# A change to a kernel

A Trainium2 kernel in raw Bass for eight cores. Each change is traced through the code before it is run; then its result is given, and at the end why.

## The inputs

From the reference program:

~~~python
kernel_name = 'mk_sandwich_d1_jaxref_1024_47e4a7'
def setup_inputs(seed: int = 0):
    np.random.seed(seed)
    _w = jnp.asarray
    def _L0_attn_setup():
        import jax, jax.numpy as jnp
        import numpy as np
        DIM = 1024
        HEADS = 16
        DIM_HEAD = 64
        B, S = (4, 2048)
        key = jax.random.key(seed)
        ks = jax.random.split(key, 6)
        sd = 1.0 / np.sqrt(DIM)
        return {'latents': jax.random.normal(ks[0], (B, S, DIM), dtype=jnp.float32), 'ln_gamma': jnp.ones((DIM,), dtype=jnp.float32), 'ln_beta': jnp.zeros((DIM,), dtype=jnp.float32), 'Wq': jax.random.normal(ks[1], (DIM, HEADS * DIM_HEAD), dtype=jnp.float32) * sd, 'Wk': jax.random.normal(ks[2], (DIM, HEADS * DIM_HEAD), dtype=jnp.float32) * sd, 'Wv': jax.random.normal(ks[3], (DIM, HEADS * DIM_HEAD), dtype=jnp.float32) * sd, 'Wo': jax.random.normal(ks[4], (HEADS * DIM_HEAD, DIM), dtype=jnp.float32) * sd}
    _L0_attn_in = _L0_attn_setup()
    def _L0_ffn_setup():
        import jax, jax.numpy as jnp
        import numpy as np
        DIM = 1024
        def _reference_tuple_inner(x, W_r, W_k, W_v, mu_r, mu_k):
            B, T, C = x.shape
            x_prev = jnp.concatenate([jnp.zeros((B, 1, C), x.dtype), x[:, :-1, :]], axis=1)
            xr = mu_r * x + (1.0 - mu_r) * x_prev
            xk = mu_k * x + (1.0 - mu_k) * x_prev
            r = jax.nn.sigmoid(jnp.einsum('btc,dc->btd', xr, W_r))
            k = jnp.einsum('btc,dc->btd', xk, W_k)
            k_act = jnp.square(jax.nn.relu(k))
            out = r * jnp.einsum('btc,dc->btd', k_act, W_v)
            new_state = x[:, -1, :]
            return (out, new_state)
        key = jax.random.key(seed)
        ks = jax.random.split(key, 6)
        B, T, C = (8, 2048, DIM)
        x = jax.random.normal(ks[0], (B, T, C), dtype=jnp.float32)
        s = 1.0 / np.sqrt(C)
        W_r = jax.random.uniform(ks[1], (C, C), jnp.float32, -s, s)
        W_k = jax.random.uniform(ks[2], (C, C), jnp.float32, -s, s)
        W_v = jax.random.uniform(ks[3], (C, C), jnp.float32, -s, s)
        mu_r = jax.random.uniform(ks[4], (C,), jnp.float32)
        mu_k = jax.random.uniform(ks[5], (C,), jnp.float32)
        return {'x': x, 'W_r': W_r, 'W_k': W_k, 'W_v': W_v, 'mu_r': mu_r, 'mu_k': mu_k}
    _L0_ffn_in = _L0_ffn_setup()
    _d = {
        "L0_attn_latents": _L0_attn_in["latents"],
        "L0_attn_ln_gamma": _L0_attn_in["ln_gamma"],
        "L0_attn_ln_beta": _L0_attn_in["ln_beta"],
        "L0_attn_Wq": _L0_attn_in["Wq"],
        "L0_attn_Wk": _L0_attn_in["Wk"],
        "L0_attn_Wv": _L0_attn_in["Wv"],
        "L0_attn_Wo": _L0_attn_in["Wo"],
        "L0_ffn_W_r": _L0_ffn_in["W_r"],
        "L0_ffn_W_k": _L0_ffn_in["W_k"],
        "L0_ffn_W_v": _L0_ffn_in["W_v"],
        "L0_ffn_mu_r": _L0_ffn_in["mu_r"],
        "L0_ffn_mu_k": _L0_ffn_in["mu_k"],
    }
    _x0 = _d["L0_attn_latents"]
    _d["L0_attn_latents"] = jax.random.normal(jax.random.fold_in(jax.random.key(seed), 1), (8, 4096, 1024), dtype=_x0.dtype)
    del _x0
    return _d
~~~

## The kernel

This version passes the check below. Parts that the changes do not touch are left out, as marked.

~~~python
import numpy as np
import concourse.bass as bass
import concourse.mybir as mybir
from concourse.bass_utils import run_bass_kernel_spmd
F32 = mybir.dt.float32
BF16 = mybir.dt.bfloat16
U8 = mybir.dt.uint8
AF = mybir.ActivationFunctionType
ALU = mybir.AluOpType
AX = mybir.AxisListType
EPS = 1e-5
S, D = 4096, 1024
CT = D // 128
NT = S // 128
NCH = S // 512
NP = 8
P1 = 2
PA = 4
P2 = NP - P1
NITEM = NP * 16
NB = NITEM * 8
NU = NITEM * 16
SC = 3
EB = 6
XR = 8
VLAG = 2
FB = 6
ATT_END = 8 * P1 * 16
NC = 9
TILE0 = [4 * c for c in range(8)] + [30]
NTILE = [4] * 7 + [2, 2]
MAIN_END = NB + 8
def tok(c):
    return 128 * NTILE[c]
def tile(c, t):
    return TILE0[c] + t
def chunk_end(c):
    return 52 if c == 0 else P1 * 16 + P2 * (TILE0[c] + NTILE[c]) // 2
def item_of(i):
    if i < P1 * 16:
        return i // 16, i % 16
    j = i - P1 * 16
    if j < 16:
        return P1 + j % 8 // 2, 2 * (j // 8) + j % 2
    if j < 24:
        return P1 + PA + j % 4 // 2, 2 * ((j - 16) // 4) + j % 2
    if j >= 14 * P2:
        return P1 + (j - 14 * P2) % P2, 14 + (j - 14 * P2) // P2
    return P1 + (j % (2 * P2)) // 2, 2 * (j // (2 * P2)) + j % 2
TAIL_BANKS = 6
LAG_O = 13
def make_groups():
    seq = []
    m = 2 * NCH
    pend = None
    def project(p, ch, is_q):
        nonlocal m, pend
        seq.append(("kq", p, ch, is_q, m))
        if pend is not None:
            seq.append(("nrm", pend))
        pend = m // 4 if m % 4 == 3 else None
        m += 1
    def finish(f):
        nonlocal pend
        seq.append(("nrm", pend))
        seq.append(("fin", f))
        pend = None
    for ch in range(NCH):
        for is_q in (0, 1):
            project(1, ch, is_q)
    finish(1)
    for f, p0, p1, v in ((2, P1, P1 + PA, "va"), (3, P1 + PA, NP, "vb")):
        for ch in range(NCH):
            for p in range(p0, p1):
                project(p, ch, 0)
            seq += [(v, ch, it) for it in range(4)]
        for ch in range(2):
            for p in range(p0, p1):
                project(p, ch, 1)
        finish(f)
    for f in range(4, 7):
        for ch in (2 * f - 6, 2 * f - 5):
            for p in range(P1, NP):
                project(p, ch, 1)
        finish(f)
    def tiles(kind, c):
        return [(kind, c, t, ec) for t in range(NTILE[c]) for ec in range(2)]
    def turns(c):
        return [("x", c, n) for n in range(4)]
    def keys(c):
        return [("k", c, f) for f in range(8)]
    seq += tiles("o", 0) + tiles("o", 1) + tiles("r", 0) + [("gap", 0, n) for n in range(6)]
    for c in range(1, 8):
        if c > 1:
            seq += tiles("o", c)
        v = tiles("v", c - 1)
        seq += keys(c - 1) + (v if c < 7 else v[:4] + turns(7) + v[4:])
        if c < 7:
            seq += tiles("r", c)
    seq += tiles("o", 8) + tiles("r", 7) + keys(7) + turns(8) + tiles("v", 7)
    seq += keys(8) + tiles("r", 8) + tiles("v", 8)
    g = 0
    b = FB
    flip = 0
    late = False
    groups, slots = [], {}
    for grp in seq:
        kind = grp[0]
        if kind == "o" and grp[2:] == (0, 0):
            b = max(b, 8 * chunk_end(grp[1]) + LAG_O)
        if kind == "vb":
            parts = (8,)
        elif kind == "r":
            parts = (4, 4)
        elif kind in ("k", "v"):
            parts = (3, 3, 2)
        elif kind in ("nrm", "fin", "x"):
            parts = (1,)
        elif kind == "gap":
            parts = (0,)
        else:
            parts = ((4, 4), (3, 3, 2))[flip]
            flip = 1 - flip
        if late or b + (6 if kind in ("o", "v", "r") else len(parts)) > NB + VLAG:
            late = True
        first = None if late else b
        if not late:
            done = 0
            for n in parts:
                if n:
                    slots.setdefault(b, []).append((g, done, done + n))
                done += n
                b += 1
        groups.append((None if kind == "gap" else g, first, None if late else b - 1) + grp)
        if kind != "gap":
            g += 1
    return groups, slots
GROUPS, SLOTS = make_groups()
REAL = [x for x in GROUPS if x[0] is not None]
KIND_OF = [x[3:] for x in REAL]
G_OF = {x[3:]: x[0] for x in REAL}
TAIL = min(x[0] for x in REAL if x[1] is None)
ENDS = {}
for _x in GROUPS:
    if _x[1] is not None:
        ENDS.setdefault(_x[2], []).append(_x)
LATE = [x for x in GROUPS if x[1] is None]
def bank_of(g):
    return 7 if g < TAIL else (g - TAIL) % TAIL_BANKS
EV_OF = []
_n = {"d": 0, "a": 0}
for _x in REAL:
    _acts = _x[3] in ("o", "k", "x")
    _who = "a" if _x[3] == "r" or (_x[1] is None and _acts) else "d"
    _n[_who] += 1
    EV_OF.append((_who, _n[_who]))
T_OF, T_KIND, T_COUNT = {}, [], []
for _x in REAL:
    if _x[3] in ("o", "v") and _x[6] == 0:
        T_OF[_x[3:6]] = len(T_KIND)
        T_KIND.append(_x[3:6])
        T_COUNT.append(sum(k[0] == _x[3] for k in T_KIND[(len(T_KIND) - 1) % 4::4]))
TH_AT = {}
for _x in REAL:
    if _x[3] == "r" and _x[1] is not None:
        TH_AT.setdefault(2 * _x[2] + 2, []).append(_x)
W_SEQ = []
_busy = [None, None]
_order = [("wo", 0), ("wr", 0)]
for _c in range(1, 7):
    _order += ([("wo", _c)] if _c > 1 else []) + [("wk", _c - 1), ("wv", _c - 1), ("wr", _c)]
for _n, (_name, _wc) in enumerate(_order + [("wk", 6)]):
    W_SEQ.append((_name, _wc, _n % 2, _busy[_n % 2]))
    _end = ("o", 1, 3, 1) if _n == 0 else (_name[1], _wc, NTILE[_wc] - 1, 1)
    _busy[_n % 2] = G_OF[("k", _wc, 7) if _name == "wk" else _end]
W_OF, _wn = {}, [0, 0]
for _name, _wc, _buf, _b in W_SEQ:
    _wn[_buf] += 1
    W_OF[(_name, _wc)] = (_buf, _wn[_buf])
W_TAIL = ("wo", "wv", "wr", "wk")
W_OF[("wo", 1)] = W_OF[("wo", 0)]
for _buf, _name in enumerate(W_TAIL):
    for _wc in (6, 7, 8):
        W_OF.setdefault((_name, _wc), (2 + _buf, 1))
NORM0 = [0, 4, 8, 18, 23, 26, 29, 32]
def norm_range(f):
    return NORM0[f], NORM0[f + 1]
def bias_range(f):
    return ((0, 1), (1, 1), (2, PA), (2 + PA, P2 - PA), (8, P2), (14, P2), (20, P2))[f]
def bias_of(i):
    pair, q = item_of(i)
    return pair if pair < P1 else P1 + P2 * (q // 4) + pair - P1
def fin_of(i):
    pair, q = item_of(i)
    if pair < P1:
        return pair
    return 3 + q // 4 if q >= 4 else 2 if pair < P1 + PA else 3
ITEM_OF_FIN = {}
for _i in range(NITEM):
    ITEM_OF_FIN.setdefault(fin_of(_i), _i)
FIN_AT = {i: f for f, i in ITEM_OF_FIN.items()}
FIN_ALL = ("fin", 6)
Q_N = {(0, ch): ch for ch in range(NCH)}
Q_M = [2 * ch + 1 for ch in range(NCH)]
for _x in REAL:
    if _x[3] == "kq" and _x[6]:
        Q_N[_x[4:6]] = len(Q_M)
        Q_M.append(_x[7])
XS_CH, XS_END, XS_USE = [], [], {}
for _x in REAL:
    if _x[3] in ("kq", "va", "vb") and not (_x[3] == "kq" and _x[4] < P1):
        if not XS_CH or XS_CH[-1] != _x[5 if _x[3] == "kq" else 4]:
            XS_CH.append(_x[5 if _x[3] == "kq" else 4])
            XS_END.append(None)
        XS_END[-1] = _x[0]
        XS_USE[_x[0]] = len(XS_CH) - 1
XS_FIRST = {min(g for g in XS_USE if XS_USE[g] == n): n for n in range(len(XS_CH))}
WQ_AT = [28, 29, 32, 33, 64, 65]
WF_AT = [m for m in range(34, 68) if m not in WQ_AT]
KV_END = G_OF[("vb", NCH - 1, 3)]
COST = {"sq": 0.45, "ksq": 0.45, "os": 1.1, "vs": 1.1, "B": 1.35, "C": 0.8, "C2": 1.4, "D": 0.9,
        "X": 1.75, "Y": 1.75, "Z": 0.3, "E": 1.1}
def pieces(grp):
    kind = grp[3]
    if kind == "kq":
        return [("sq", grp[7], grp[0])]
    if kind == "k":
        return [("ksq", grp[4], grp[5])]
    if kind in ("o", "v"):
        c, t, ec = grp[4:]
        out = [("os" if kind == "o" else "vs", c, t, ec)]
        if ec == 1:
            out += [(stage, c, t) for stage in (("B", "C", "C2", "D") if kind == "o" else ("E",))]
            if kind == "o" and t == NTILE[c] - 1 and c < 7:
                out += [("X", c, k) for k in range(0, CT, 2)]
        return out
    if kind == "r" and grp[4] < 7 and grp[5:] == (NTILE[grp[4]] - 1, 1):
        return [("Y", grp[4], k) for k in range(0, CT, 2)] + [("Z", grp[4], 0)]
    if kind == "x" and grp[5] == 3:
        first, then = ("X", "Y") if grp[4] == 7 else ("Y", "X")
        out = [(stage, grp[4], k) for stage in (first, then) for k in range(0, CT, 2)]
        return out + [("Z", 7, 0)] if grp[4] == 7 else out
    return []
DELAY = {"B": (("os", 1), 2), "C": (("B", None), 0), "C2": (("C", None), 0), "D": (("C2", None), 2),
         "E": (("vs", 1), 2)}
FIRST = {"os": "B", "C": "D", "vs": "E"}
TR_LAG = 5
ON_ACT = ("D", "E")
RANK = {"D": 0, "ksq": 0, "Y": 1, "X": 1, "Z": 1, "os": 2, "B": 2, "C": 2, "C2": 2, "vs": 3, "E": 3}
def plan_pieces():
    plan, mixes, queue, late = [], [], [], {}
    waiting = [x for x in GROUPS if x[1] is None]
    put = {}
    main_end = {x[3:]: x[2] for x in GROUPS}
    def at_batch(what):
        return put.get(what, 4 * NB)
    def may_go(what, b):
        kind, c, k = what[0:3]
        if kind == "X" and c < 7:
            return (c == 0 or at_batch(("Z", c - 1, 0)) <= b and main_end[("k", c - 1, 7)] <= b) and \
                at_batch(("D", c, NTILE[c] - 1)) + TR_LAG + tok(c) * 7 * (k + 2) // 2048 <= b
        if kind == "Z":
            return at_batch(("X", c, CT - 2)) <= b and at_batch(("Y", c, CT - 2)) <= b
        if kind in DELAY:
            (before, ec), delay = DELAY[kind]
            if at_batch((before, c, k) if ec is None else (before, c, k, ec)) + delay > b:
                return False
        i = tile(c, k) - 2
        return kind not in FIRST or i < 0 or any(
            (FIRST[kind], c2, i - TILE0[c2]) in put for c2 in range(NC) if 0 <= i - TILE0[c2] < NTILE[c2])
    def group_may_go(grp, b):
        kind, c, *rest = grp[3:]
        if kind == "o":
            needs = [] if b >= MAIN_END + 3 else [("none", 0, 0)]
        elif kind == "x":
            needs = [("D", c, NTILE[c] - 1)] + ([("Z", 7, 0)] if c == 8 else [("Z", 6, 0)])
        elif kind in ("r", "k"):
            needs = [("X" if kind == "r" else "Y", c, CT - 2)]
        else:
            needs = [("ksq", c, CT - 1)]
        if kind in ("o", "v") and T_OF[(kind, c, rest[0])] >= 4:
            was, c2, t2 = T_KIND[T_OF[(kind, c, rest[0])] - 4]
            needs.append(("D" if was == "o" else "E", c2, t2))
        return all(at_batch(what) < b - 1 for what in needs)
    b = 0
    while b < MAIN_END + 1 or waiting or mixes or queue:
        step = (b - 9) % 8 if 9 <= b < 9 + 8 * NITEM else 7
        room = 1.95 - (0.75, 1.1, 1.05, 1.05, 0.55, 0, 0, 0)[step]
        tail = b > MAIN_END
        here = GROUPS_AT.get(b, [])
        if tail and waiting and group_may_go(waiting[0], b):
            here = [waiting.pop(0)]
            late[here[0][3:]] = b
        now = []
        for grp in here:
            if grp[0] is not None and EV_OF[grp[0]][0] == "d":
                room -= 0.75
            for what in pieces(grp):
                if what[0] in ("sq", "ksq"):
                    now.append(what)
                    put[what] = b
                    room -= 0 if tail and what[0] in ON_ACT else COST[what[0]]
                elif what[0] in ("X", "Y", "Z"):
                    mixes.append(what)
                else:
                    queue.append(what)
        if tail:
            queue = sorted(queue + mixes, key=lambda what: RANK[what[0]])
            mixes = []
        for todo in (mixes, queue):
            skipped = set()
            for what in list(todo):
                cost = COST[what[0]]
                if tail:
                    cost = 0.3 if what[0] in ON_ACT else 1.2 if what[0] in "XY" else cost
                if what[0] in skipped or room < 0.6 * cost:
                    skipped.add(what[0])
                elif may_go(what, b):
                    room -= cost
                    put[what] = b
                    todo.remove(what)
                    now.append(what)
                else:
                    skipped.add(what[0])
        plan.append(now)
        b += 1
        assert b < 2 * NB
    return plan, late
GROUPS_AT = {}
for _x in GROUPS:
    if _x[2] is not None:
        GROUPS_AT.setdefault(_x[2], []).append(_x)
PLAN, LATE_AT = plan_pieces()
PLAN_AT = {what: b for b, now in enumerate(PLAN) for what in now}
ENDS_AT = {x[3:]: LATE_AT.get(x[3:], x[2]) for x in GROUPS}
GROUP_LATE = {LATE_AT[x[3:]]: x for x in LATE}
def on_act(what):
    return what[0] in ON_ACT and PLAN_AT[what] > MAIN_END
ACT_FROM = {kind: min(tile(*what[1:]) for what in PLAN_AT if what[0] == kind and on_act(what))
            for kind in ON_ACT}
def build_nc():
    nc = bass.Bass("TRN2", target_bir_lowering=False)
    x_h = nc.dram_tensor("x", [S, D], F32, kind="ExternalInput").ap()
    w1_h = nc.dram_tensor("w1", [128, CT * 512], F32, kind="ExternalInput").ap()
    w2a_h = nc.dram_tensor("w2a", [128, CT * 256], F32, kind="ExternalInput").ap()
    w2b_h = nc.dram_tensor("w2b", [128, CT * 2304], F32, kind="ExternalInput").ap()
    wf_h = {n: nc.dram_tensor(n, [128, CT * D], F32, kind="ExternalInput").ap()
            for n in ("wo", "wr", "wk", "wv")}
    gam_h = nc.dram_tensor("gamma", [128, CT], F32, kind="ExternalInput").ap()
    bet_h = nc.dram_tensor("beta", [128, CT], F32, kind="ExternalInput").ap()
    mur_h = nc.dram_tensor("mur", [128, CT], F32, kind="ExternalInput").ap()
    muk_h = nc.dram_tensor("muk", [128, CT], F32, kind="ExternalInput").ap()
    out_h = nc.dram_tensor("out", [S, D], F32, kind="ExternalOutput").ap()
    xt_hbm = nc.dram_tensor("xt_h", [NCH * 128, CT * 512], BF16, kind="Internal").ap()
    qt_hbm = nc.dram_tensor("qt_h", [NP * 128, S], BF16, kind="Internal").ap()
    attn_hbm = nc.dram_tensor("attn_h", [D, S], BF16, kind="Internal").ap()
    xn_hbm = nc.dram_tensor("xn_h", [S, D], BF16, kind="Internal").ap()
    wf_hbm = {n: nc.dram_tensor(n + "_b", [128, CT * D], BF16, kind="Internal").ap()
              for n in ("wo", "wr", "wk", "wv")}
    def sem(name):
        return nc.alloc_semaphore(name)
    def sems(name, n):
        return [sem(f"{name}{i}") for i in range(n)]
    d_x = sems("d_x", XR)
    d_w1 = sem("d_w1")
    d_w2a = sem("d_w2a")
    d_w2b = sem("d_w2b")
    d_wq = sems("d_wq", 3)
    d_wc = sem("d_wc")
    d_wb = sem("d_wb")
    d_xt = sem("d_xt")
    d_xs = sems("d_xs", 2)
# ... lines 373 to 428 left out
    fence = nc.alloc_sbuf_tensor("fence", [128, 212800], U8)
    base = 16512
    def at(name, cols, dtype, offset):
        return nc.alloc_sbuf_tensor_at(name, [128, cols], dtype, offset=base + offset)
# ... lines 433 to 438 left out
    w1_sb = at("w1_sb", CT * 512, BF16, 159744)
    wq_sb = [at(f"wq{i}_sb", 2 * D, BF16, o) for i, o in enumerate((155648, 176128, 147456))]
    exp_sb = at("exp_sb", EB * 1024, BF16, 180480)
    xall_sb = at("xall_sb", NCH * CT * 512, BF16, 32768)
# ... lines 443 to 449 left out
    wf_sb = [at(f"wf{i}_sb", CT * D, BF16, o) for i, o in
             enumerate((131072, 147456, 32768, 49152, 65536, 81920))]
    at3b_sb = at("at3b_sb", CT * 512, BF16, 98304)
    xkb_sb = at("xkb_sb", CT * 512, BF16, 106496)
    xnT_sb = at("xnT_sb", CT * 528, BF16, 163840)
    T_sb = [at(f"T{i}_sb", D, F32, o) for i, o in enumerate((172288, 24576, 28672, 176384))]
    o6 = 192768
    os_sb = at("os_sb", 512, F32, o6)
# ... lines 458 to 488 left out
    ps = nc.alloc_psum_tensor("ps", [128, 4096], F32)
# ... lines 490 to 494 left out
    def n_dma(i, k):
        return 16 * (i // k + 1)
    def bank(g, n=512):
        return ps[:, 512 * bank_of(g):512 * bank_of(g) + n]
    def x_chunk(ch, c, n0=0, n=512):
        o = (ch * CT + c) * 512 + n0
        return xall_sb[:, o:o + n]
    def k_at(p, c0, n):
        if p < P1:
            return k1_sb[:, p * S + c0:p * S + c0 + n]
        return k2_sb[:, (p - P1) * S + c0:(p - P1) * S + c0 + n]
    def v_at(p, kt, j):
        if p < P1:
            o = kt * P1 * 128 + p * 128 + 32 * j
            return v1_sb[:, o:o + 32]
        o = kt * P2 * 128 + (p - P1) * 128 + 32 * j
        return v2_sb[:, o:o + 32]
    def mix_k(c):
        return mix_sb if c < 7 else xkb_sb
    def at3(c):
        return at3_sb if c < 8 else at3b_sb
    def wait_emptied(e, g):
        who, n = EV_OF[g]
        e.wait_ge(s_fea if who == "a" else s_fev, n)
    def wait_normed(e, i):
        if i < ACT_FROM["D"]:
            e.wait_ge(s_xn, i + 1)
        else:
            e.wait_ge(s_xna, i + 1 - ACT_FROM["D"])
    def wait_last_norm(e, i):
        if i < ACT_FROM["E"]:
            e.wait_ge(s_n5, i + 1)
        else:
            e.wait_ge(s_n5a, i + 1 - ACT_FROM["E"])
    def wait_t_free(e, n):
        if n >= 4:
            kind, c, t = T_KIND[n - 4]
            if kind == "o":
                wait_normed(e, tile(c, t))
                e.wait_ge(d_x1w[n % 4], 16 * T_COUNT[n - 4])
            else:
                e.wait_ge(d_out[n % 4], 16 * T_COUNT[n - 4])
    def t_half(n, ec):
        return T_sb[n % 4][:, 512 * ec:512 * ec + 512]
    def qst_at(n):
        return qst_sb[:, (n % 3) * 512:(n % 3 + 1) * 512]
    def wait_qst_free(e, n):
        if n >= 3:
            e.wait_ge(d_qs[n % 3], n_dma(n - 3, 3))
            e.wait_ge(s_sq, Q_M[n - 3] + 1)
    def run_sync(e):
# ... lines 546 to 550 left out
        def q_load(i):
            p, q = item_of(i)
            n = Q_N[(p, q // 2)]
            e.wait_ge(d_qs[n % 3], n_dma(n, 3))
            if i >= 6:
                e.wait_ge(s_sct, 16 * (i - 5))
            e.dma_start(out=q_sb[:, (i % 6) * 256:(i % 6 + 1) * 256],
                        in_=qt_hbm[p * 128:(p + 1) * 128, q * 256:q * 256 + 256]
                        ).then_inc(d_q[i % 6], 16)
        def attn_store(i):
            p, q = item_of(i)
            e.wait_ge(s_att, i + 1)
            e.dma_start(out=attn_hbm[p * 128:(p + 1) * 128, q * 256:(q + 1) * 256],
                        in_=attb_sb[:, (i % 2) * 256:(i % 2 + 1) * 256]).then_inc(d_at[i % 2], 16)
        def xs_load(n):
            if n < 2:
                e.wait_ge(s_pv, NT)
            else:
                e.wait_ge(s_fmm, XS_END[n - 2] + 1)
            e.wait_ge(d_xt, 16 * NCH)
            ch = XS_CH[n]
            e.dma_start(out=xs_sb[n % 2][:], in_=xt_hbm[ch * 128:(ch + 1) * 128, :]
                        ).then_inc(d_xs[n % 2], 16)
# ... lines 574 to 587 left out
        def weight_load(b, n, k):
            name, wc, buf, before = W_SEQ[n]
            if k:
                e.wait_ge(s_sct, min(2 * b, NU))
            elif before is None:
                e.wait_ge(s_fmm, (KV_END if n == 0 else G_OF[FIN_ALL]) + 1)
                e.wait_ge(d_wb, 16 * 32)
            else:
                e.wait_ge(s_fmm, before + 1)
            e.dma_start(out=wf_sb[buf][:, k * D:(k + 1) * D],
                        in_=wf_hbm[name][:, k * D:(k + 1) * D]).then_inc(d_wl[buf], 16)
        def tail_weights(k):
            e.wait_ge(s_sct, NU)
            e.wait_ge(s_vs, NB)
            for n in range(CT):
                e.dma_start(out=wf_sb[2 + k][:, n * D:(n + 1) * D],
                            in_=wf_hbm[W_TAIL[k]][:, n * D:(n + 1) * D]).then_inc(d_wl[2 + k], 16)
        def transposes(c):
            for s in range(2):
                e.wait_ge(d_xn[s], 16 * (TILE0[c] + NTILE[c]) // 2)
            if c == 0:
                wait_emptied(e, G_OF[FIN_ALL])
            else:
                e.wait_ge(s_mix, c)
            for k in range(CT):
                t0 = 128 * TILE0[c]
                e.dma_start_transpose(out=xnT_sb[:, k * 528 + 16:k * 528 + 16 + tok(c)],
                                      in_=xn_hbm[t0:t0 + tok(c), k * 128:(k + 1) * 128]
                                      ).then_inc(d_tr[k], 16)
# ... lines 617 to 625 left out
        w_at = {}
        for n, (_, _, _, before) in enumerate(W_SEQ):
            b = ENDS_AT[KIND_OF[KV_END] if n == 0 else FIN_ALL] + 2 if before is None else \
                ENDS_AT[KIND_OF[before]] + 1
# ... lines 630 to 659 left out
        def rstd(i):
            e.wait_ge(s_stat, i + 1)
            sc = rs_sb[:, i % 4:i % 4 + 1]
            if i >= 4:
                e.wait_ge(s_xa, i - 3)
            e.activation(sc, mv_sb[:, 2 * (i % 4) + 1:2 * (i % 4) + 2], AF.Ln, scale=1.0 + EPS,
                         bias=ceps2_c)
            e.drain()
            e.activation(sc, sc, AF.Exp, scale=-0.5).then_inc(s_rstd, 1)
        def turned(ch, c):
            n = ch * CT + c
            if n == 0:
                e.wait_ge(d_wc, 64)
            e.wait_ge(s_tr, n + 1)
            e.activation(x_chunk(ch, c), ps[:, (n % 3) * 512:(n % 3 + 1) * 512], AF.Identity,
                         scale=gcol[:, c:c + 1], bias=bcol[:, c:c + 1]).then_inc(s_tev, 1)
        def key_or_query(ch, r):
            m = 2 * ch + r
            e.wait_ge(s_pq, m + 1)
            src = ps[:, (4 + r) * 512:(5 + r) * 512]
            if r == 0:
                dst = k_at(0, ch * 512, 512)
            else:
                wait_qst_free(e, ch)
                dst = qst_at(ch)
            e.activation(dst, src, AF.Copy).then_inc(s_pqe, 1)
        def value(ch, t):
            kt = 4 * ch + t
            e.wait_ge(s_pv, kt + 1)
            e.activation(v1_sb[:, kt * P1 * 128:(kt + 1) * P1 * 128],
                         ps[:, (6 + kt % 2) * 512:(6 + kt % 2) * 512 + P1 * 128],
                         AF.Copy).then_inc(s_pve, 1)
# ... lines 692 to 704 left out
        def gate(g, c, t, ec):
            if c >= 1 and t < NTILE[c - 1]:
                wait_emptied(e, G_OF[("v", c - 1, t, ec)])
            e.wait_ge(s_fmm, g + 1)
            e.activation(rt_sb[:, t * D + ec * 512:t * D + ec * 512 + 512], bank(g), AF.Tanh,
                         scale=0.5).then_inc(s_fea, 1)
# ... lines 711 to 784 left out
    def run_vector(e):
# ... lines 786 to 795 left out
        def norm_column(n, count):
            e.wait_ge(s_pn, count)
            return e.reduce_max(qm_sb[:, n:n + 1], ps[:, 3 * 512:4 * 512], axis=AX.X)
# ... lines 799 to 818 left out
        def fin_parts(p):
            n0, n1 = norm_range(p)
            e.drain()
            for j in range(4):
                op = e.tensor_scalar_mul(rf_sb[:, j:4 * (n1 - n0):4], qm_sb[:, n0:n1], msk_c[:, j:j + 1])
            op.then_inc(s_rf, 1)
        def most(dst, src, lo, n, r):
            return e.reduce_max(dst, src[:, lo:lo + n * r].rearrange("p (c r) -> p r c", r=r), axis=AX.X)
        def fin_max(f, src):
            if f < 2:
                return most(km_sb[:, 12:14], src, 0, NCH, 2)
            if f == 2:
                most(km_sb[:, 0:PA], src, 0, NCH, PA)
                return most(km_sb[:, P2:P2 + PA], src, NCH * PA, 2, PA)
            if f == 3:
                most(km_sb[:, PA:P2], src, 0, NCH, P2 - PA)
                return most(km_sb[:, P2 + PA:2 * P2], src, NCH * (P2 - PA), 2, P2 - PA)
            return most(km_sb[:, P2:2 * P2], src, 0, 2, P2)
        def fin_bias(f):
            k, n = bias_range(f)
            a = 12 if f < 2 else PA if f == 3 else 0
            b = 13 if f < 2 else a + P2
            e.drain()
            e.scalar_tensor_tensor(prod_sb[:, 0:n], km_sb[:, a:a + n], 1.0 / 64.0,
                                   km_sb[:, b:b + n], ALU.mult, ALU.mult).then_inc(s_prod, 1)
            e.wait_ge(s_root, f + 1)
            e.tensor_scalar_mul(bias_cols[:, k:k + n], root_sb[:, 0:n], -1.0).then_inc(s_bias, 1)
# ... lines 846 to 852 left out
        for a, b1 in (mur_c, muk_c):
            e.tensor_scalar(b1[:], a[:], -1.0, 1.0, ALU.mult, ALU.add)
        def emptied(grp):
            g, _, _, kind, *rest = grp
            if g is None or EV_OF[g][0] == "a":
                return
# ... lines 859 to 908 left out
        def half_stats(n, ec, i, k, eps, signal):
            e.drain()
            d = ln[i % 2]
            e.bn_stats(d["st"][k][:, 6 * ec:6 * ec + 6], t_half(n, ec))
            if ec == 1:
                e.drain()
                e.bn_aggr(d["mv"][k], d["st"][k])
                e.drain()
                e.tensor_scalar_add(d["ve"][k], d["mv"][k][:, 1:2], eps).then_inc(signal, 1)
        def normed(dst, src, i, k):
            d = ln[i % 2]
            return e.tensor_scalar(dst, src, d["mv"][k][:, 0:1], d["rs"][k], ALU.subtract, ALU.mult)
# ... lines 921 to 1052 left out
        for b in range(MAIN_END):
            step = (b - 9) % 8
            if 9 <= b < 9 + 8 * NITEM and step == 0:
                attention((b - 9) // 8, 0)
            for grp in ENDS.get(b, ()):
                emptied(grp)
            if 9 < b < 9 + 8 * NITEM and 1 <= step <= 4:
                attention((b - 9) // 8, step)
# ... lines 1061 to 1070 left out
        def turn(ch, c):
            n = ch * CT + c
            if n >= 3:
                e.wait_ge(s_tev, n - 2)
            for t in range(4):
                if c == 0:
                    e.wait_ge(s_xa, 4 * ch + t + 1)
                xo = ((4 * ch + t) % EB) * D + c * 128
                mm = e.matmul(ps[:, (n % 3) * 512 + t * 128:(n % 3) * 512 + t * 128 + 128],
                              xa_sb[:, xo:xo + 128], ident_sb[:], start=True, stop=True)
            mm.then_inc(s_tr, 1)
        def key_or_query(ch, r):
            e.wait_ge(s_tev, CT * (ch + 1))
            e.wait_ge(d_w1, 32)
            if ch >= 1:
                e.wait_ge(s_pqe, 2 * ch + r - 1)
            for c in range(CT):
                mm = e.matmul(ps[:, (4 + r) * 512:(5 + r) * 512],
                              w1_sb[:, r * D + c * 128:r * D + c * 128 + 128], x_chunk(ch, c),
                              start=(c == 0), stop=(c == CT - 1))
            mm.then_inc(s_pq, 1)
        def value(ch, t):
            kt = 4 * ch + t
            if kt >= 2:
                e.wait_ge(s_pve, kt - 1)
            for c in range(CT):
                o = 2 * D + c * P1 * 128
                mm = e.matmul(ps[:, (6 + kt % 2) * 512:(6 + kt % 2) * 512 + P1 * 128],
                              x_chunk(ch, c, t * 128, 128), w1_sb[:, o:o + P1 * 128],
                              start=(c == 0), stop=(c == CT - 1))
            mm.then_inc(s_pv, 1)
        def norms(dst):
            for j in range(4):
                mm = e.matmul(dst[32 * j:32 * j + 32, :], onesw[:], sq_sb[:, j * 512:(j + 1) * 512],
                              start=True, stop=True, tile_position=(0, 32 * j))
            return mm
        def fin(dst, p):
            n0, n1 = norm_range(p)
            return e.matmul(dst[:, 0:4 * (n1 - n0)], ones_f[:], rf_sb[:, 0:4 * (n1 - n0)],
                            start=True, stop=True)
        def pre_norms(n):
            e.wait_ge(s_sq, 4 * n + 4)
            if n:
                e.wait_ge(s_pnr, n)
            norms(ps[:, 3 * 512:4 * 512]).then_inc(s_pn, 1)
# ... lines 1116 to 1275 left out
    def run_gpsimd(e):
# ... lines 1277 to 1287 left out
        def square(m, src):
            if m >= 4:
                e.wait_ge(s_pn, m // 4)
            e.tensor_tensor(sq_sb[:, (m % 4) * 512:(m % 4 + 1) * 512], src, src, ALU.mult).then_inc(s_sq, 1)
        def q_store(n, p, ch):
            e.dma_start(out=qt_hbm[p * 128:(p + 1) * 128, ch * 512:(ch + 1) * 512],
                        in_=qst_at(n)).then_inc(d_qs[n % 3], 16)
        def root(p):
            np_ = bias_range(p)[1]
            e.wait_ge(s_prod, p + 1)
            e.tensor_tensor(root_sb[:, 0:np_], prod_sb[:, 0:np_], half_c[:, 0:np_],
                            ALU.pow).then_inc(s_root, 1)
# ... lines 1300 to 1311 left out
        def x_load(i):
            e.dma_start(out=x3_sb[:], in_=x_h[i * 128:(i + 1) * 128, :]).then_inc(d_xres, 16)
        def behind(stage, c, k, *rest):
# ... lines 1315 to 1338 left out
            elif stage == "E":
# ... lines 1340 to 1342 left out
                e.dma_start(out=out_h[i * 128:(i + 1) * 128, :], in_=T_sb[n % 4][:], accum_op=ALU.add
                            ).then_inc(d_out[n % 4], 16)
        def first_pass(grp):
            g, _, _, kind, *rest = grp
            if kind == "fin":
                root(rest[0])
# ... lines 1349 to 1369 left out
            elif m in WF_AT:
                n, k = divmod(WF_AT.index(m), 8)
                n = ("wo", "wr", "wk", "wv")[n]
                e.dma_start(out=wf_hbm[n][:, k * D:(k + 1) * D],
                            in_=wf_h[n][:, k * D:(k + 1) * D]).then_inc(d_wb, 16)
        for b in range(len(PLAN)):
            for grp in ENDS.get(b, ()):
                first_pass(grp)
            for what in PLAN[b]:
                behind(*what)
# ... lines 1380 to 1386 left out
def _prep_inputs(L0_attn_latents, L0_attn_ln_gamma, L0_attn_ln_beta, L0_attn_Wq,
# ... lines 1388 to 1392 left out
    pair = lambda a: a.reshape(D, NP, 2, 2, 32).transpose(0, 1, 3, 2, 4).reshape(D, D)
    wq, wk, wv = np.asarray(L0_attn_Wq), np.asarray(L0_attn_Wk), pair(np.asarray(L0_attn_Wv))
    wo = pair(np.asarray(L0_attn_Wo).T).T
    w2 = [cols(w, 1, 2) for w in (wk, wq)]
    w3 = [[cols(w, p, p + 1) for p in range(P1, NP)] for w in (wk, wq)]
    com = {
        "w1": f(np.concatenate([cols(wk, 0, 1), cols(wq, 0, 1), cols(wv, 0, P1)], axis=1)),
        "w2a": f(np.concatenate(w2, axis=1)),
        "w2b": f(np.concatenate(w3[0] + [cols(wv, P1, P1 + PA), cols(wv, P1 + PA, NP)] + w3[1], axis=1)),
        "wo": f(rows(wo).reshape(128, -1)),
        "wr": f(rows(np.asarray(L0_ffn_W_r).T).reshape(128, -1)),
        "wk": f(rows(np.asarray(L0_ffn_W_k).T).reshape(128, -1)),
        "wv": f(rows(np.asarray(L0_ffn_W_v).T).reshape(128, -1)),
        "gamma": f(np.asarray(L0_attn_ln_gamma).reshape(CT, 128).T),
# ... lines 1407 to 1411 left out
def kernel(**inputs):
    x, com = _prep_inputs(**inputs)
    B = x.shape[0]
    nc = build_nc()
    in_maps = [dict(com, x=np.ascontiguousarray(x[b])) for b in range(B)]
    res = run_bass_kernel_spmd(nc, in_maps, core_ids=list(range(B)))
    return np.stack([np.asarray(r["out"], dtype=np.float32) for r in res.results], axis=0)
~~~

## The check

Each version is built for the chip and then run in the instruction-level simulator with its race detector on. The run must end, and the outputs must be finite and agree with the reference within bounds. A version can fail by a data race, a semaphore race, a deadlock, NaN or inf, wrong values, a read of memory that it has not written, or a refusal by the build. The simulator fills memory that was never written with NaN and refuses most reads of bytes that still belong to an earlier tile.

## Change 1, to the kernel above

~~~diff
--- before.py
+++ after.py
@@ -112,7 +112,7 @@
             parts = (8,)
         elif kind == "r":
             parts = (4, 4)
-        elif kind in ("k", "v"):
+        elif kind in ("k", "v") and grp[1] < 5:
             parts = (3, 3, 2)
         elif kind in ("nrm", "fin", "x"):
             parts = (1,)
@@ -169,7 +169,7 @@
 _order = [("wo", 0), ("wr", 0)]
 for _c in range(1, 7):
     _order += ([("wo", _c)] if _c > 1 else []) + [("wk", _c - 1), ("wv", _c - 1), ("wr", _c)]
-for _n, (_name, _wc) in enumerate(_order + [("wk", 6)]):
+for _n, (_name, _wc) in enumerate(_order + [("wo", 7), ("wk", 6)]):
     W_SEQ.append((_name, _wc, _n % 2, _busy[_n % 2]))
     _end = ("o", 1, 3, 1) if _n == 0 else (_name[1], _wc, NTILE[_wc] - 1, 1)
     _busy[_n % 2] = G_OF[("k", _wc, 7) if _name == "wk" else _end]
~~~

### Trace

1. Hunk 1: in `make_groups`, `k` and `v` groups with `grp[1] >= 5` leave `(3, 3, 2)` and fall to the alternating `((4, 4), (3, 3, 2))[flip]`; this moves `SLOTS`, `ENDS`, `TAIL`, `EV_OF`, `bank_of` and `PLAN`. Hunk 2: `("wo", 7)` enters `W_SEQ` before `("wk", 6)`; this moves `wf_sb[0..1]`, the `d_wl` counts and `W_OF`.

2. Old schedule. `chunk_end(6)` = 32 + 6*28/2 = 116, so `o6` starts at max(b, 8*116+13 = 941). Chunk 5 starts at 845 and uses 20+24+24+16 = 84, ending at 929, so 941 stands. `o6` ends at 961, `k5` at 985, `v5` at 1009. `r6` takes 1009, 1011, ..., 1019; at 1021, 1021+6 > NB+VLAG = 1026, so its last two groups and everything after are late.

3. New schedule. The alternating groups before `o6` number 16+72+20+36 plus whole `o` chunks of 8, all even, so `flip` is 0. `o6` is 941-961, `k5` 961-981, `v5` 981-1001, `r6` 1001-1017 (last start 1015, 1021 <= 1026). `o7` starts at max(1017, 8*122+13 = 989) = 1017: group (0,0) has 1023 and takes two batches, (0,1) has 1025 and takes three, ending at 1021. At 1022, 1028 > 1026, so tile 1 is late. `TAIL` is now the group ("o",7,1,0).

4. Can `o7` get weights in the main phase? `tail_weights` waits for `s_sct` at NU and `s_vs` at NB, which would block a main-phase group. With hunk 2, though, `W_OF[("wo", 7)]` is set before the `setdefault` loop, so it is not (2, 1). `_order` has 2+3+5*4 = 25 entries; `("wo", 7)` is n = 25, buffer 1, and `("wk", 6)` is n = 26, buffer 0. Counts are 13 and 14, matching loads 1,3,...,25 and 0,2,...,26. The deadlock is avoided.

5. Reuse of buffers. Buffer 1 at n = 25 was last used by n = 23, `wv5`; `before` is ("v",5,3,1), its last reader, and `s_fmm` gates the load. Buffer 0 at n = 26 held `wr6` (n = 24), with `before` ("r",6,3,1). Both overwrites follow the last read.

6. Timing. `wo7` starts at batch 1000+1 = 1001, needed at 1017. `wk6` starts at 1016+1 = 1017 and `k6` is late. `weight_load` clamps with `min(2 * b, NU)`, so a piece beyond batch 1024 still has a reachable wait. Whether the sync loop reaches every such piece lies in omitted lines 630-659. That stays a risk, not a finding.

7. Does `X` of chunk 6 precede `r6` at 1001? It needs k5's end (980) and `D(6,3)`, about 970, plus 5 plus 512*7*(k+2)/2048: 14 batches for k = 6, so about 989. Four pieces at the head of the room list fit before 1001 by estimate. `Y(6)` now enters at 1016 as a main mix; `mixed` is omitted, but chunks 0 to 5 take the same route.

8. `o7` tile 0 changes its emptier: not late, so `EV_OF` gives "d" rather than "a", and `wait_emptied` uses the same table. `bank_of` gives 7 for it and the late groups count from the new `TAIL`. Both tile 0 groups end before `MAIN_END` = 1032, so the Vector loop's `ENDS` reaches them.

9. T buffers. The sequence order is unchanged, so `T_OF` is too. Tile 28 reuses the slot of v5 tile 0, and `wait_t_free` waits on its `d_out` count. `v5` tile 0 finishes near 985, so its `E` is planned long before `os` at 1018.

10. Norm stage. `os` ec 1 is at 1021 or later, `B` 1023 or later, `D` 1025 or later: it may fall on either side of `MAIN_END`. `ACT_FROM["D"]` is computed from the plan and becomes 29 if `D(7,0)` stays on Vector; `wait_normed` follows it. How `behind` and `run_scalar` treat a chunk 7 tile in the main phase is omitted.

11. Attention input. `at3(7)` is `at3_sb`, as for chunks 0 to 6; items up to 122 finish near batch 985, ahead of 1017. `at3_load` is omitted, so its place in the sync stream cannot be confirmed.

12. Gate. `r6` waits for `v5` groups through `wait_emptied`, all main. `TH_AT` peaks at 2*1016+2 = 2034 < 2048.

13. Weighing: no printed line breaks, and the hunks fit each other: the shortened groups pull `o7` tile 0 into the main phase and the added load serves it. The riskiest new access is the read of `wf_sb[1]` by `o7`, closed by `W_OF` giving (1, 13) and the `s_fmm` wait on `v5`. A pass is forecast; the leading alternative is a hang from the unseen sync or scalar ordering.

Verdict before the run: it passes the check (chance of passing: 66 in 100).

### Result

The version passed the check.

## Why change 1 passed

A near version deadlocked:

~~~text
DeadlockException: Deadlock detected!
simulate(): machine quiescent with 5 timeline(s) still parked — deadlock:
  Core 0: SP waits for DVE, DVE waits for PE, PE waits for SP.
  Core 0: SP is stuck at I-1420 (EventSemaphore, just before kernel.py:563): s_att (Sem179) is 126 and must be >= 127. DVE I-12512 (TensorTensor, kernel.py:1051) would add 1, but comes 18 instructions after I-12494, where DVE is stuck; 1 more instruction would add to it.
[cut]
~~~

From that version to this one:

~~~diff
--- before.py
+++ after.py
@@ -170,5 +170,5 @@
 for _c in range(1, 7):
     _order += ([("wo", _c)] if _c > 1 else []) + [("wk", _c - 1), ("wv", _c - 1), ("wr", _c)]
-for _n, (_name, _wc) in enumerate(_order + [("wk", 6)]):
+for _n, (_name, _wc) in enumerate(_order + [("wo", 7), ("wk", 6)]):
     W_SEQ.append((_name, _wc, _n % 2, _busy[_n % 2]))
     _end = ("o", 1, 3, 1) if _n == 0 else (_name[1], _wc, NTILE[_wc] - 1, 1)
~~~

The weak place is `("o", 7, 0, ec)`. Shorter `k5`, `v5` groups end `r6` at batch 1017, so `o7` starts there, inside the main phase, with PE still due to serve attention. Its weights must therefore arrive before attention ends.

`_order + [("wo", 7), ("wk", 6)]` secures that. `W_OF[("wo", 7)]` becomes (1, 13), so `W_OF.setdefault` no longer gives (2, 1). Load 25 goes into buffer 1 behind `e.wait_ge(s_fmm, before + 1)`, where `before` is `("v", 5, 3, 1)`, the last reader of `wv5`; it is planned from batch 1001.

The near version lacks this entry. Its `wo7` comes only from `tail_weights(0)`, which waits for `s_sct` at `NU` and `s_vs` at `NB`. The Vector loop takes up item 126 at 9 + 8*126 = 1017, the batch where `o7` begins. The message agrees: SP stands at `s_att` 126, needing 127, in `attn_store(126)`; DVE waits for PE, PE for SP. PE's semaphore is not named; likely it is `d_wl[2]`.

In the kernel before the change `o7` was late, after attention, so tail weights served it. The deciding rule comes from the code: a main-phase group cannot depend on a load that waits for the end of attention.

On a chip. No chip run of this version is shown, and a pass in the simulator leaves that open.

The trace in hindsight. The forecast was right. Step 4 decided it: it named the `tail_weights` waits that would block a main-phase `o7` and the entry that avoids them; step 3 put `o7` at 1017. Steps 6, 10 and 11 left doubts on omitted lines: whether the sync loop reaches every piece of `wk6`, how a chunk 7 tile is handled around `MAIN_END`, and where `at3_load` stands. The pass settles these for the simulator only. Step 7 rested partly on an estimate of room, and step 9 on an estimate of when `E` is planned.

To carry over. When shorter groups pull work from a late phase into the main phase, check which load supplies its operands and whether that load waits for the main phase to end.
